# A change to a kernel

A Trainium2 kernel in raw Bass. Each change is traced through the code before it is run; then its result is given, and at the end why.

## The inputs

The reference program's inputs, by name, type and shape:

~~~text
x: float32 [64, 64, 16, 16]
L0_conv_gamma1: float32 [64]
L0_conv_beta1: float32 [64]
L0_conv_w1: float32 [64, 64, 3, 3]
L0_conv_gamma2: float32 [64]
L0_conv_beta2: float32 [64]
L0_conv_w2: float32 [64, 64, 3, 3]
L0_conv_pat: int32 [3, 3]
L0_ffn_router_w: float32 [8, 64]
L0_ffn_w1: float32 [8, 682, 64]
L0_ffn_w2: float32 [8, 64, 682]
L0_ffn_w3: float32 [8, 682, 64]
~~~

## The kernel

This version passes the check below. Parts that the changes do not touch are left out, as marked.

~~~python
from contextlib import ExitStack
import concourse.bass as bass
from concourse import mybir
ALU = mybir.AluOpType
ACT = mybir.ActivationFunctionType
AX = mybir.AxisListType
F32 = mybir.dt.float32
F32R = mybir.dt.float32r
BF16 = mybir.dt.bfloat16
I32 = mybir.dt.int32
RED_MAX = bass.bass_isa.ReduceOp.max
ROUND = 1.5 * 2.0 ** 23
LEVELS = 15.0
NOT_CHOSEN = -1e30
def conv_moe_kernel(nc, x, gamma1, beta1, w1, gamma2, beta2, w2, pat, router_w, ew1, ew2, ew3, out):
    N, C, H, W = x.shape
    E, HID, _ = ew1.shape
    HW = H * W
    HALF = N // 2
    S = 512
# ... lines 21 to 25 left out
    GP = 2 * GH
    TOK = N * HW
    TAPS = 9
    ROW = C + 2
    T = 512
    TH = T // 2
    REG = TOK + T
    DUMMY = E * REG
    SNAPS = (4, 6, 8, 10, 12, 14, NS)
    FULL = [(2 * TOK * n // NS - E * (T - 1)) // T // 2 * 2 for n in SNAPS]
    AHEAD = SNAPS[0] + 2
    NF = FULL[-1]
    NH = ((2 * TOK - NF * T) // TH + E - 1 + 1) // 2 * 2
    NT = NF + NH // 2
    NPAD = E * (TH // 128)
# ... lines 41 to 49 stand in the diff
    xs = nc.dram_tensor("expert_rows", [E * REG + TH, ROW], F32).ap()
    yout = nc.dram_tensor("result_rows", [2 * TOK, C], F32).ap()
    wsc = nc.dram_tensor("expert_w13", [E * 128, WST], F32).ap()
    w2sc = nc.dram_tensor("expert_w2", [E * 128, KT * C], F32).ap()
    with ExitStack() as ctx:
        def sb(name, shape, dt=F32):
            return ctx.enter_context(nc.sbuf_tensor(name, shape, dt))
        def sem(name):
            return ctx.enter_context(nc.semaphore(name))
        bank = [ctx.enter_context(nc.psum_tensor(f"bank{i}", [128, 512], F32)) for i in range(8)]
        ident = sb("ident", [128, 128])
        same_half = sb("same_half", [128, 128])
        pair = sb("pair", [128, 128])
        half_col = sb("half_col", [128, 2])
        fold = sb("fold", [128, C])
        before = sb("before", [128, 128], BF16)
# ... lines 66 to 72 left out
        pad_off = sb("pad_off", [128, TH // 128, E])
# ... lines 74 to 115 left out
        mm = sb("route_pref", [128, GP])
        oh = sb("one_hot", [128, 2, GP, E])
        chosen = sb("chosen", [128, GP + 1, E], BF16)
        pos = sb("positions", [128, GP + 1, E])
        base = sb("base", [128, E])
        bases = sb("base_by_pair", [128, NP, E])
        counts = sb("base_by_level", [128, LV, E])
        gate = sb("gates", [128, 2, NS, GH])
        gsum = sb("gate_sum", [128, NS, GH])
        tm = sb("tile_map_work", [128, 8, LV, E])
        run = sb("tile_map_sums", [128, 2, 2 * LV * E])
        th = sb("half_map_work", [128, 6, E])
        tcol = sb("tile_map_col", [128, 5])
        twide = sb("tile_map_wide", [128, 2, 128])
        expert_of = sb("tile_expert", [128, 2, 128])
        tmap = sb("tile_map", [1, 4, 128], I32)
# ... lines 132 to 146 stand in the diff
            n = 1
            for d in shape:
                n *= d
            v = cb[:, free[0]:free[0] + n]
            free[0] += n
            assert free[0] <= NS * S
            if len(shape) == 1:
                return v
            names = "abc"[:len(shape)]
            return v.rearrange(f"p ({' '.join(names)}) -> p {' '.join(names)}",
                               **{names[i]: shape[i] for i in range(1, len(shape))})
        xrow = [carve(4, ROW) for u in range(2)]
        hl = [carve(4, 2, C) for u in range(2)]
        sbuf = [carve(T) for u in range(3)]
        hbuf = [carve(T) for k in range(HT)] + [wide[:].rearrange("p g c -> p (g c)")[:, 0:T]]
        second = [carve(4) for u in range(2)]
        ysb = [carve(T) for u in range(2)]
# ... lines 164 to 170 stand in the diff
        small_in = sem("small_in")
        gb_in = sem("gamma_beta_in")
        const_p = sem("const_pool")
        const_v = sem("const_vector")
        zero_p = sem("zeroed_pool")
        p_step = sem("pool_step")
        v_step = sem("vector_step")
        cen_rdy = sem("centred_ready")
        sq_rdy = sem("squares_ready")
        var_rdy = sem("var_ready")
        sd_rdy = sem("sd_ready")
        rstd_rdy = sem("rstd_ready")
        bc_rdy = sem("rstd_spread_ready")
        y_rdy = sem("y_ready")
# ... lines 185 to 202 left out
        c1_rdy = sem("conv1_copied")
        x1_rdy = sem("x1_ready")
        x1_kept = sem("x1_kept")
        rT_rdy = sem("rows_turned")
        lg_rdy = sem("logits_ready")
        rn_rdy = sem("rows_normed")
        rs_rdy = sem("row_squares_ready")
        rsd_rdy = sem("row_sd_ready")
        ch_rdy = sem("chosen_ready")
        pos_rdy = sem("positions_ready")
        slot_rdy = sem("slots_ready")
        scat = [sem(f"row_scatter{u}") for u in range(2)]
        rr_rdy = sem("router_rows_centred")
        rT2 = sem("router_turned")
# ... lines 217 to 224 stand in the diff
        ex_rdy = sem("exp_ready")
        ex_go = sem("exp_go")
        dummy_out = sem("dummy_out")
        map_rdy = sem("map_cols_ready")
        mapT_rdy = sem("map_turned")
        tmap_rdy = sem("tile_map_ready")
        padi_rdy = sem("pad_slots_ready")
        pad_cp = sem("pad_slot_copied")
        pad_out = [sem(f"pad_out{u}") for u in range(2)]
        xr_in = [[sem(f"{n}_rows_in{u}") for u in range(2)] for n in ("tile", "second")]
        wt_in = [[sem(f"{n}_w_in{u}") for u in range(2)] for n in ("tile", "second")]
        split_rdy = sem("split_ready")
        xt_rdy = sem("xT_ready")
        xt_sb = sem("xT_copied")
        h1_rdy = sem("h1_ready")
        h3_rdy = sem("h3_ready")
# ... lines 241 to 256 left out
        def wait_apart(eng, sem_, value):
            eng.wait_ge(sem_, value)
            eng.sem_inc(passed, 1)
        def stripe(t, s):
            return t[:, bass.ds(s * S, S)]
# ... lines 262 to 301 left out
        h1_ps, h3_ps, y_ps = bank[0:3], bank[3:6], bank[6]
        turn_ps = bank[7]
        def w_bank(b):
            return bank[6 + b % 2]
# ... lines 306 to 308 left out
        def gate_of(k, p):
            return gate[:, k, bass.ds(2 * p, 2), :].rearrange("p a g -> p (a g)").unsqueeze(2).broadcast_to([128, GP, C])
# ... lines 311 to 313 left out
        def _(sp):
            for p in range(NP):
                if p >= 2:
                    sp.wait_ge(x_in[p % 2], 32 * (p // 2))
                for h in range(2):
                    sp.dma_start(xb[64 * h:64 * h + 64, 2 * S * p:2 * S * (p + 1)]
                                 .rearrange("c (i p) -> c i p", i=2 * IMG), xv[h, p]).then_inc(x_in[p % 2], 16)
                if p == 1:
                    for k, w in enumerate((w1, w2)):
                        sp.dma_start(wc[:, k, :], w.rearrange("o i a b -> o (i a b)")).then_inc(small_in, 16)
                    sp.dma_start(pati[:], pat.rearrange("a b -> (a b)").partition_broadcast(C)).then_inc(small_in, 16)
                    sp.dma_start(rw[:], router_w).then_inc(small_in, 16)
            for k, v in enumerate((gamma1, beta1, gamma2, beta2)):
                for h in range(2):
                    sp.dma_start(gb[64 * h:64 * h + 64, k:k + 1],
                                 v.rearrange("(c a) -> c a", a=1)).then_inc(gb_in, 16)
# ... lines 330 to 359 stand in the diff
            sp.wait_ge(w_out, 32 * E)
            def scattered(stripes):
                for u in range(2):
                    sp.wait_ge(scat[u], 16 * 2 * GH * (stripes // 2))
            def load_rows(j, u, two=0):
                sp.wait_ge(split_rdy, j + 1)
                n = T >> two
                for i in range(1 + two):
                    at = tmap[0:1, two, bass.ds(2 * j - 2 * NF + i if two else j, 1)]
                    src = sp.value_load(at, min_val=0, max_val=DUMMY if two else DUMMY - T)
                    sp.dma_start(xrow[u][:, 2 * i:2 * i + n // 128, :],
                                 xs[bass.ds(src, n), :].rearrange("(p g) c -> p g c", g=n // 128)
                                 ).then_inc(xr_in[i][u], 16)
            def load_weights(j, u, two=0, first=False):
                for i in range(1 + two):
# ... lines 375 to 382 stand in the diff
                                 ).then_inc(wt_in[i][u], 16)
            scattered(SNAPS[0])
            for u in range(2):
                load_rows(u, u)
                load_weights(u, u, first=True)
            for u in range(2):
                load_rows(2 + u, u)
            for level in range(LV):
                if level:
                    scattered(SNAPS[level])
                with sp.Fori(FULL[level - 1] // 2 - 1 if level else 1, FULL[level] // 2 - 1) as pair_:
                    j = 2 * pair_
                    for u in range(2):
                        load_weights(j + u, u)
                        load_rows(j + u + 2, u)
            sp.wait_ge(tmap_rdy, 2)
            for u in range(2):
                sp.wait_ge(pad_out[u], 16 * NPAD // 2)
            for u in range(2):
                load_weights(NF - 2 + u, u)
                load_rows(NF + u, u, two=1)
            with sp.Fori(NF // 2, NT // 2 - 1) as pair_:
                j = 2 * pair_
                for u in range(2):
                    load_weights(j + u, u, two=1)
                    load_rows(j + u + 2, u, two=1)
            for u in range(2):
                load_weights(NT - 2 + u, u, two=1)
            for u in range(2):
                sp.wait_ge(y_out[u], 64 * (NT // 2))
            def results(p, v):
                sp.wait_ge(fin_rdy, 2 * p + 2)
                for k in range(2):
                    sp.dma_start(yk[k][v].rearrange("q (i n) -> q i n", i=2),
                                 yout[bass.ds(p * 4 * S + k * TOK, 4 * S), :]
                                 .rearrange("(i q g) c -> q i (g c)", i=2, g=GH)).then_inc(yk_in[v], 16)
            with sp.Fori(0, NP // RING) as turn:
                for v in range(RING):
                    results(RING * turn + v, v)
            sp.wait_ge(o_out, 32 * NP)
        @block.gpsimd
        def _(pool):
# ... lines 425 to 428 left out
            made(nc.gpsimd.memset(ident[:], 0.0))
            made(nc.gpsimd.affine_select(out=ident[:], in_=ident[:], compare_op=ALU.not_equal, fill=1.0,
                                         base=0, pattern=[[-1, 128]], channel_multiplier=1))
            made(nc.gpsimd.tensor_copy(ident_bf[:], ident[:]))
# ... lines 433 to 441 left out
            iota(pad_off[:], [[128, TH // 128], [0, E]], 0, 1)
# ... lines 443 to 460 left out
            for k in range(2):
                for d in range(2):
                    ins = P.tensor_tensor(wdup[:, k, :, d, :], wc[:, k, :].rearrange("o (i t) -> o t i", t=TAPS),
                                          patf[:].unsqueeze(2).broadcast_to([C, TAPS, C]), ALU.mult)
# ... lines 465 to 468 left out
            def stage(s, u):
                wait_apart(pool, slot_rdy, s + 1)
                if not isinstance(s, int) or s >= 2:
                    wait_apart(pool, scat[u], (s - u) * 128)
                nc.gpsimd.tensor_copy(rows[u][:], rows_all[:, bass.ds(s, 1)].rearrange("p a g r -> p (a g r)"))
                nc.gpsimd.tensor_copy(slot[u][:], slot_all[:, bass.ds(s, 1)].rearrange("p a k -> p (a k)")
                                      ).then_inc(staged, 1)
                wait_apart(pool, staged, s + 1)
            def scatter(u, k, groups=range(GH)):
                for g in groups:
                    nc.gpsimd.indirect_dma_start(
                        xs, bass.IndirectOffsetOnAxis(ap=slot[u][:, k * GH + g:k * GH + g + 1], axis=0),
# ... lines 481 to 491 left out
            def scatter_y(j, u):
                wait_apart(pool, yr_sb, j + 3)
                for g in range(4):
                    nc.gpsimd.indirect_dma_start(
                        yout, bass.IndirectOffsetOnAxis(ap=destc[u][:, g:g + 1], axis=0),
                        yrow[u][:, g, :], None, bounds_check=2 * TOK - 1, oob_is_err=False
                    ).then_inc(y_out[u], 16)
            def scatter_pad(n, u):
                if not isinstance(n, int) or n >= 2:
                    pool.wait_ge(pad_out[u], (n - u) * 8)
                nc.gpsimd.tensor_copy(pads[u][:], padi_flat[:, bass.ds(n, 1)]).then_inc(pad_cp, 1)
                wait_apart(pool, pad_cp, n + 1)
                nc.gpsimd.indirect_dma_start(
                    xs, bass.IndirectOffsetOnAxis(ap=pads[u][:], axis=0),
# ... lines 506 to 512 left out
            assert AHEAD % 2 == 0
# ... lines 514 to 519 left out
            assert J1 < NF - 2
# ... lines 521 to 541 left out
        def _(act):
# ... lines 543 to 547 left out
            def square(p, v):
                for u in range(2):
# ... lines 550 to 554 left out
                    nc.scalar.activation(stripe(yb, s), cen_ps[v][u][:], ACT.Copy).then_inc(y_cen, 1)
# ... lines 556 to 563 left out
            def keep_conv1(s, u):
                act.wait_ge(cv_rdy, s + 3)
                nc.scalar.activation(stripe(cb, s), conv_ps[u][:], ACT.Copy).then_inc(c1_rdy, 1)
# ... lines 567 to 572 left out
            act.wait_ge(aff_rdy, 2)
            def squares(p):
                for u in range(2):
                    s = 2 * p + u
                    act.wait_ge(x1_rdy, s + 3)
                    nc.scalar.activation(stripe(xb, s), x1[u][:], ACT.Copy).then_inc(x1_kept, 1)
                for u in range(2):
                    act.wait_ge(rT_rdy, 2 * p + u + 1)
                    nc.scalar.activation(sq[:, u, :], rT_ps[u][:], ACT.Square).then_inc(rs_rdy, 1)
            def route(p, first=False, last=0):
                act.wait_ge(rsd_rdy, 2 * p + 1)
                nc.scalar.activation(st[:, 1, :], st[:, 0, :], ACT.Sqrt).then_inc(rsd_rdy, 1)
                if not last:
                    for u in range(2):
# ... lines 587 to 601 stand in the diff
            for s in range(4):
                affine(1, s, s % 2)
            squares(0)
            pairs(act, route)
            act.wait_ge(ex_go, 1)
            nc.scalar.activation(lg[:], lg[:], ACT.Exp).then_inc(ex_rdy, 1)
            nc.scalar.activation(top2[:], top2[:], ACT.Exp).then_inc(ex_rdy, 1)
            nc.scalar.activation(silu_first[:], half_col[:, 0:1], ACT.Silu)
            def silu(j, k):
                m = 128 if k < HT else HR
                act.wait_ge(h1_rdy, KT * j + k + 1)
# ... lines 613 to 621 stand in the diff
                nc.scalar.activation(ysb[u], y_ps[:], ACT.Copy).then_inc(y_sb, 1)
            def tile(j, u, two, first=False, last=0):
                if not first:
                    copy_y(j - 1, 1 - u)
                for k in range(KT):
                    silu(j, k)
                if last != 1:
                    copy_xT(j + 1, 1 - u)
            copy_xT(0, 0)
            tiles(act, tile)
            copy_y(NT - 1, 1)
            def store(p):
                act.wait_ge(o_rdy, 2 * p + 6)
                for h in range(2):
                    act.dma_start(outv[h, bass.ds(p, 1)].rearrange("a c i p -> (a c) i p"),
                                  xb[64 * h:64 * h + 64, bass.ds(2 * S * p, 2 * S)]
# ... lines 638 to 641 left out
        def _(dve):
            class Chain:
                base = 0
                def begin(self, n=0, per=0):
                    self.at, self.k, self.per = n, 0, per
                    return self
                def __call__(self, ins, *between):
                    self.k += 1
                    ins.then_inc(self.sem, 1)
                    for work in between:
                        work()
                    dve.wait_ge(self.sem, self.base + self.at * self.per + self.k)
                def end(self):
                    assert self.k == self.per, self.k
            def chain(name):
                c = Chain()
                c.sem = sem(name)
                return c
            V = nc.vector
            one = chain("vector_straight").begin()
            dve.sem_inc(o_rdy, 4)
            for s_ in (qp_rdy, x1_rdy, split_rdy, yr_sb):
                dve.sem_inc(s_, 2)
# ... lines 665 to 672 stand in the diff
            one(V.memset(same_half[:], 0.0))
            V.memset(same_half[0:64, 0:64], 1.0 / C)
            one(V.memset(same_half[64:128, 64:128], 1.0 / C))
            one(V.memset(half_col[:], 0.0))
            V.memset(half_col[0:64, 0:1], 1.0 / C)
            V.memset(half_col[64:128, 1:2], 1.0 / C)
            dve.wait_ge(const_p, 1)
            one(V.tensor_tensor(centre[:], ident[:], same_half[:], ALU.subtract))
            one(V.tensor_tensor(fold[:], ident[:, 0:C], ident[:, C:2 * C], ALU.add))
            for h in range(2):
                one(V.tensor_scalar(pair[:, C * h:C * h + C], fold[:], 0.5, None, ALU.mult))
            one(V.tensor_scalar(region[:], region[:], float(REG), None, ALU.mult))
            one(V.tensor_copy(base[:], region[:, 0, :]))
            V.tensor_copy(token[:], token0[:]).then_inc(const_v, 1)
# ... lines 687 to 692 left out
            def rstd(c, *between):
                var, sd_, r, w = (st[:, k] for k in range(4))
                fill = [(f,) for f in between] + [()] * (4 - len(between))
                c(V.reciprocal(r, sd_), *fill[0])
                c(V.tensor_tensor(w, var, r, ALU.mult), *fill[1])
                c(V.tensor_tensor(w, w, r, ALU.mult), *fill[2])
                c(V.tensor_scalar(w, w, -0.5, 1.5, ALU.mult, ALU.add), *fill[3])
                c(V.tensor_tensor(r, r, w, ALU.mult))
            ln = chain("vector_layernorm")
            def spread(p, v):
                c = ln.begin(p, 5)
# ... lines 704 to 706 left out
                rstd(c)
                dve.wait_ge(bc_rdy, 2 * p + 2)
                V.tensor_copy(wide[:], st[:, 2, :].unsqueeze(2).broadcast_to([128, GP, C])).then_inc(rstd_rdy, 1)
                c.end()
            def norm(p, v):
# ... lines 712 to 716 left out
                for u in range(2):
                    s = 2 * p + u
                    dve.wait_ge(y_rdy, s + 2)
                    V.bn_stats(bn[:, 0, bass.ds(s, 1), :].rearrange("p a n -> p (a n)"), stripe(yb, s))
# ... lines 721 to 723 left out
            V.memset(hbuf[HT], 0.0)
# ... lines 725 to 733 left out
            def batch_norm(l, of):
# ... lines 735 to 743 left out
                one(V.tensor_tensor(t[:, 0:1], m2_, t[:, 0:1], ALU.subtract))
# ... lines 745 to 754 left out
                V.scalar_tensor_tensor(aff[:, l, 1:2], gb[:, 2 * l + 1:2 * l + 2], LEVELS, t[:, 3:4],
                                       ALU.mult, ALU.subtract).then_inc(aff_rdy, 1)
# ... lines 757 to 770 left out
            def stats1(s, u):
                dve.wait_ge(c1_rdy, s + 3)
                c = b_chain.begin(s, 1)
                c(V.bn_stats(bn[:, 1, bass.ds(s, 1), :].rearrange("p a n -> p (a n)"), stripe(cb, s)))
# ... lines 775 to 777 left out
            pipelined(dve, lambda s, u: quantise(0, s, u),
                      lambda s, u: None if isinstance(s, int) and s == 0 else stats1(s - 1, 1 - u), NS)
            stats1(NS - 1, 1)
            batch_norm(1, 1.0 / (LEVELS * LEVELS))
            r_chain = chain("vector_route")
            def add_conv(p, u):
                s = 2 * p + u
                dve.wait_ge(cv_rdy, s + NS + 3)
                dve.wait_ge(x_res, NS)
                dve.wait_ge(x1_kept, s + 1)
                dve.wait_ge(lg_rdy, p + 1)
                V.scalar_tensor_tensor(x1[u][:], conv_ps[u][:], 1.0 / (LEVELS * LEVELS), stripe(xb, s),
                                       ALU.mult, ALU.add).then_inc(x1_rdy, 1)
            def of_pair(t, p):
                v = t[:, bass.ds(2 * p, 2)]
                return v.rearrange("p a g e -> p (a g) e") if len(t.shape) == 4 else v.rearrange("p a g -> p (a g)")
# ... lines 794 to 815 stand in the diff
                        ins = V.tensor_tensor(rows_s[:, :, 0:C], rT_ps[u][:].rearrange("p (g c) -> p g c", c=C),
                                              wideof(st[:, 2, GH * u:GH * u + GH], C), ALU.mult)
                        if u == 1:
                            ins.then_inc(rn_rdy, 1)
                    return work
# ... lines 821 to 833 stand in the diff
                c(V.tensor_reduce(m1[:], ra[:], AX.X, ALU.max), norm_rows(1))
                c(V.tensor_tensor(lgs, ra[:], wideof(m1[:], E), ALU.subtract),
                  lambda: V.tensor_copy(rows_p[:, :, C], token[:]))
                c(V.scalar_tensor_tensor(rb[:], lgs, 0.0, first_pref[:], ALU.is_equal, ALU.mult), next_conv[0])
                c(V.tensor_reduce(mm[:], rb[:], AX.X, ALU.max), next_conv[1])
                c(V.tensor_tensor(oh[:, 0], rb[:], wideof(mm[:], E), ALU.is_equal),
                  lambda: V.tensor_copy(rows_p[:, :, C + 1], mm[:]))
                c(V.scalar_tensor_tensor(ra[:], oh[:, 0], NOT_CHOSEN, lgs, ALU.mult, ALU.add), quant[0])
                c(V.tensor_reduce(m2, ra[:], AX.X, ALU.max), quant[1])
                c(V.tensor_tensor(rb[:], ra[:], wideof(m2, E), ALU.is_equal),
                  lambda: V.tensor_scalar(token[:], token[:], float(4 * S), None, ALU.add))
                c(V.tensor_tensor(rb[:], rb[:], first_pref[:], ALU.mult))
                c(V.tensor_reduce(mm[:], rb[:], AX.X, ALU.max))
                c(V.tensor_tensor(oh[:, 1], rb[:], wideof(mm[:], E), ALU.is_equal))
# ... lines 848 to 851 left out
                c(V.tensor_tensor(pos[:], pos_ps.rearrange("p (g e) -> p g e", e=E),
                                  base[:].unsqueeze(1).broadcast_to([128, GP + 1, E]), ALU.add))
                c(V.tensor_tensor(rk[:], oh[:], pos[:, 0:GP, :].unsqueeze(1).broadcast_to([128, 2, GP, E]), ALU.mult),
                  lambda: V.tensor_copy(base[:], pos[:, GP, :]),
                  lambda: V.tensor_copy(bases[:, bass.ds(p, 1)].rearrange("p a e -> p (a e)"), pos[:, GP, :]))
                c(V.tensor_reduce(slot_f[:], rk[:], AX.X, ALU.add))
                V.tensor_copy(slot_all[:, bass.ds(2 * p, 2)].rearrange("p i (k g) -> p k i g", k=2),
# ... lines 859 to 867 left out
            V.memset(mm[:], 0.0).then_inc(ex_go, 1)
            for level, n in enumerate(SNAPS):
                one(V.tensor_copy(counts[:, level, :], bases[:, n // 2 - 1, :]))
            tiles_of, begin, cnt, a, in_, tmp = (tm[:, k] for k in range(6))
            flat = lambda v: v.rearrange("p l e -> p (l e)")
            cum = tm[:, 6]
            for n in range(TH // 128):
                V.tensor_tensor(padf[:, n, :], pad_off[:, n, :], base[:], ALU.add)
            one(V.tensor_tensor(cnt, counts[:], region[:], ALU.subtract))
            V.tensor_copy(padi[:], padf[:]).then_inc(padi_rdy, 1)
            one(V.tensor_scalar(tmp, cnt, -(T / 2 - 0.5), 1.0 / T, ALU.add, ALU.mult))
            one(V.tensor_scalar(cum, tmp, ROUND, -ROUND, ALU.add, ALU.add))
            V.memset(begin[:, 0, :], 0.0)
            one(V.tensor_copy(begin[:, 1:LV, :], cum[:, 0:LV - 1, :]))
            one(V.tensor_tensor(tiles_of, cum, begin, ALU.subtract))
            Z = LV * E
            def less_before(out_, of):
# ... lines 885 to 891 left out
                one(V.tensor_tensor(out_, of, run[:, at, Z:Z + n], ALU.subtract))
            less_before(flat(tmp), flat(tiles_of))
            def place(a_, in_t, less_, n_of, start, rows_, reg, exps, col):
# ... lines 895 to 897 left out
                one(V.scalar_tensor_tensor(a_, a_, float(rows_), start, ALU.mult, ALU.add))
# ... lines 899 to 905 left out
            one(V.tensor_scalar(begin, begin, float(T), None, ALU.mult))
            place(flat(a), flat(in_), flat(tmp), flat(tiles_of), flat(begin), T, flat(region[:]),
                  flat(expert_no[:]), 0)
            V.tensor_copy(twide[:, 0, :], tcol[:, 2:3].broadcast_to([128, 128])).then_inc(map_rdy, 1)
# ... lines 910 to 915 left out
            one(V.tensor_tensor(first, first, tiles_of[:, LV - 1, :], ALU.min))
            one(V.scalar_tensor_tensor(first, first, float(T), begin[:, LV - 1, :], ALU.mult, ALU.add))
            one(V.tensor_tensor(rest, cnt[:, LV - 1, :], first, ALU.subtract))
            one(V.tensor_scalar(nh, rest, TH / 2 - 0.5, 1.0 / TH, ALU.add, ALU.mult))
            one(V.tensor_scalar(nh, nh, ROUND, -ROUND, ALU.add, ALU.add))
            less_before(less, nh)
            place(ah, inh, less, nh, first, TH, region[:, 0, :], expert_no[:, 0, :], 1)
            one(V.tensor_scalar(tcol[:, 4:5], tcol[:, 4:5], -float(DUMMY), float(DUMMY), ALU.mult, ALU.add))
            V.tensor_tensor(tcol[:, 1:2], tcol[:, 1:2], tcol[:, 4:5], ALU.add)
            V.tensor_copy(twide[:, 1, :], tcol[:, 3:4].broadcast_to([128, 128])).then_inc(map_rdy, 1)
            dve.wait_ge(mapT_rdy, 2)
            V.tensor_scalar(expert_of[:, 1, :], bank[5][:, 384:512], -1.0, float(E), ALU.mult, ALU.add)
            V.tensor_copy(tmap[:, 1, :], bank[5][0:1, 256:384])
# ... lines 929 to 935 stand in the diff
                if not isinstance(j, int) or j >= 2:
                    dve.wait_ge(xt_rdy, j - 1)
                xr = xrow[u][:, :, 0:C]
                n = 4 >> two
                for i in range(1 + two):
                    at = bass.ds(2 * j - 2 * NF + i if two else j, 1)
                    ins = V.tensor_scalar(second[u][:, n * i:n * i + n], xrow[u][:, n * i:n * i + n, C + 1],
                                          expert_of[:, two, at], float(TOK), ALU.not_equal, ALU.mult)
# ... lines 944 to 961 stand in the diff
                dve.wait_ge(ro_rdy, j + 3)
                if not isinstance(j, int) or j >= 2:
                    dve.wait_ge(y_out[u], (j - u) * 32)
                V.tensor_copy(destc[u][:], dest_all[:, bass.ds(j, 1), :].rearrange("p a g -> p (a g)"))
                V.tensor_reduce(yrow[u], turn_ps[:].rearrange("p (g h c) -> p g c h", g=4, h=2), AX.X, ALU.add
                                ).then_inc(yr_sb, 1)
            def tile(j, u, two, first=False, last=0):
                for k in range(KT):
                    hidden(j, u, k)
                    if k == 1 and not first:
                        rows_out(j - 1, 1 - u)
                if not last:
                    split(j + 2, u, two[2])
# ... lines 975 to 1010 left out
        def _(pe):
            mm = nc.tensor.matmul
# ... lines 1013 to 1019 left out
            def centred(p, v):
                for u in range(2):
                    s = 2 * p + u
                    pe.wait_ge(x_in[v], (p - v) * 16 + 32)
                    if not isinstance(p, int) or p >= 2:
                        pe.wait_ge(y_cen, s - 3)
                    mm(cen_ps[v][u][:], centre[:], stripe(xb, s), start=True, stop=True).then_inc(cen_rdy, 1)
            def var(p, v):
                pe.wait_ge(sq_rdy, 2 * p + 2)
                for g in range(2 * G):
                    ins = mm(var_ps[v][:, 2 * g:2 * g + 2],
# ... lines 1031 to 1033 left out
            def spread(p):
                pe.wait_ge(rstd_rdy, p + 1)
                for u in range(2):
                    if not isinstance(p, int) or p >= 1:
                        pe.wait_ge(y_rdy, 2 * p + u)
                    for g in range(G):
                        ins = mm(bc_ps[u][:, 128 * g:128 * g + 128],
                                 wide[:].rearrange("p g c -> p (g c)")[:, S * u + 128 * g:S * u + 128 * g + 128],
                                 ident[:], start=True, stop=True)
                    ins.then_inc(bc_rdy, 1)
            def step(p, v):
                if not isinstance(p, int) or p < NP - 2:
                    centred(p + 2, v)
                if not isinstance(p, int) or p < NP - 1:
# ... lines 1048 to 1068 left out
            nc.tensor.transpose(bank[7][:, 0:E], rwc[:].rearrange("e d c -> e (d c)"), ident[0:E, 0:E]).then_inc(rT2, 1)
            pe.wait_ge(wb_rdy, 2)
            def pair_up(l):
                pe.wait_ge(agg_rdy, l + 1)
                mm(bank[6][:, 0:2], pair[:], mv2[:, l, :], start=True, stop=True).then_inc(pr_rdy, 1)
            def conv(l, s, u):
# ... lines 1075 to 1079 left out
                for t in range(TAPS):
                    ky, kx = divmod(t, 3)
                    ins = mm(conv_ps[u][:], wblk[:, l, t, :], qpad[u][:, :, ky:ky + H, kx:kx + W],
# ... lines 1083 to 1088 left out
            def turn_rows(p):
                pe.wait_ge(rn_rdy, p + 1)
                for u in range(2):
                    pe.wait_ge(x1_rdy, 2 * p + u + 3)
                    for g in range(G):
                        ins = mm(rT_ps[u][:, 128 * g:128 * g + 128], x1[u][:, 128 * g:128 * g + 128],
                                 centre[:], start=True, stop=True)
                    ins.then_inc(rT_rdy, 1)
                for u in range(2):
                    for g in range(G):
                        ins = mm(lg_ps[:, 16 * (G * u + g):16 * (G * u + g) + 16], x1[u][:, 128 * g:128 * g + 128],
                                 rwt[:], start=True, stop=True)
                ins.then_inc(lg_rdy, 1)
            def conv_pair(p):
# ... lines 1103 to 1122 stand in the diff
                if last != 1:
                    turn_rows(p + 1)
                pe.wait_ge(ch_rdy, p + 2)
                mm(pos_ps, before[:], chosen[:].rearrange("p g e -> p (g e)"), start=True, stop=False)
                for g in range(GP):
                    n = GP - g
                    ins = mm(pos_ps[:, E * (g + 1):E * (GP + 1)].rearrange("p (g e) -> p g e", e=E), ones_bf[:],
                             chosen[:, g, :].unsqueeze(1).broadcast_to([128, n, E]), start=False, stop=g == GP - 1)
                ins.then_inc(pos_rdy, 1)
                if not last:
                    conv_pair(p + 2)
            conv_pair(0)
            turn_rows(0)
            conv_pair(1)
            pairs(pe, route)
            for i in range(2):
                pe.wait_ge(map_rdy, i + 1)
                mm(bank[5][0:1, 256 * i:256 * i + 128], tcol[:, i:i + 1], ident[:], start=True, stop=True)
                mm(bank[5][:, 256 * i + 128:256 * i + 256], twide[:, i, :], ident[:], start=True, stop=True
                   ).then_inc(mapT_rdy, 1)
            def turn(j, u, first=False):
                pe.wait_ge(split_rdy, j + 3)
                if not first:
                    pe.wait_ge(yr_sb, j + 1)
                for g in range(4):
                    ins = nc.tensor.transpose(turn_ps[:, 128 * g:128 * g + 128],
                                              hl[u][:, g, :, :].rearrange("p d c -> p (d c)"), ident[:])
                ins.then_inc(xt_rdy, 1)
            def up(j, u, k, two=0):
                n = KT * j + k
                if k == 0:
                    pe.wait_ge(wt_in[0][u], (j - u) * 16 + 32)
                    if two:
# ... lines 1156 to 1172 stand in the diff
                wait_apart(pe, mul_rdy, KT * j + k + 5)
                for e in range(1 + two):
                    rows_ = slice(TH * e, TH * e + (T >> two))
                    for i in range(k, k + 2):
                        h = 64 * (i % 2)
                        ins = mm(y_ps[h:h + 64, rows_], w2buf[e][u][:, i, :], hbuf[i][:, rows_],
                                 start=i < 2 and e == 0, stop=i >= KT - 2 and e == two)
                ins.then_inc(w2_rdy, 1)
            def rows_out(j, u, last=False):
                pe.wait_ge(y_sb, j + 2)
                if not last:
                    pe.wait_ge(xt_sb, j + 2)
                else:
                    pe.wait_ge(yr_sb, j + 2)
                for g in range(4):
                    ins = nc.tensor.transpose(turn_ps[:, 128 * g:128 * g + 128], ysb[u][:, 128 * g:128 * g + 128],
                                              ident[:])
                ins.then_inc(ro_rdy, 1)
            def tile(j, u, two, first=False, last=0):
                for k in range(KT):
                    up(j, u, k, two[0])
# ... lines 1194 to 1197 left out
                for k in range(0, KT, 2):
                    down(j, u, k, two[0])
# ... lines 1200 to 1202 left out
            def turn_back(p, v):
                pe.wait_ge(g1_rdy, p + 1)
                pe.wait_ge(o_rdy, 2 * p + 2)
                for u in range(2):
                    for g in range(G):
                        ins = nc.tensor.transpose(fin_ps[v % 2][u][:, 128 * g:128 * g + 128],
                                                  yk[0][v][:, S * u + 128 * g:S * u + 128 * g + 128], ident[:])
# ... lines 1210 to 1215 left out
def kernel(**inputs):
# ... lines 1217 to 1222 left out
    for name in _INS:
        a = np.ascontiguousarray(inputs[name])
        arrays[f"in_{name}"] = a
        args.append(nc.dram_tensor(f"in_{name}", a.shape, mb.dt.from_np(a.dtype), kind="ExternalInput").ap())
    shape = inputs['x'].shape
    args.append(nc.dram_tensor("out_0", shape, mb.dt.from_np(np.dtype("float32")), kind="ExternalOutput").ap())
# ... lines 1229 to 1231 left out
~~~

## The check

Each version is built for the chip and then run in the instruction-level simulator with its race detector on. The run must end, and the outputs must be finite and agree with the reference within bounds. A version can fail by a data race, a semaphore race, a deadlock, NaN or inf, wrong values, a read of memory that it has not written, or a refusal by the build. The simulator fills memory that was never written with NaN and refuses most reads of bytes that still belong to an earlier tile.

## Change 1, to the kernel above

~~~diff
--- before.py
+++ after.py
@@ -41,9 +41,8 @@
     HT = HID // 128
     HR = HID - HT * 128
     KT = HT + 1
-    WST = (2 * HT + 1) * 128
+    WST = KT * 128
     LV = len(SNAPS)
-    TAIL3 = 64
     assert NS == 16 and C == 64 and E == 8 and KT == 6 and HR <= 64 and NT % 2 == 0 and NPAD % 4 == 0
     xv = x.rearrange("(h p i) c a b -> h p c i (a b)", h=2, i=2 * IMG)
     outv = out.rearrange("(h p i) c a b -> h p c i (a b)", h=2, i=2 * IMG)
@@ -132,15 +131,14 @@
         padf = sb("pad_slot_f", [128, TH // 128, E])
         padi = sb("pad_slot", [128, TH // 128, E], I32)
         pads = [sb(f"pad_now{u}", [128, 1], I32) for u in range(2)]
-        wr = sb("w13_rows", [128, 2, HT, C])
-        wt = sb("w13_tail", [128, C])
+        wr = sb("w13_rows", [128, HT, 2, C])
+        wt = sb("w13_tail", [HR, 2, C])
         wr2 = sb("w2_rows", [C, HID])
-        wsp = sb("w13_split", [128, 2 * HT + 1, 2, C], F32R)
-        wstk = sb("w13_stacked", [128, WST], F32R)
+        wstk = sb("w13_stacked", [128, WST])
         w2s = sb("w2_stacked", [128, KT, C])
-        wbuf = [[sb(f"w13_{u}", [128, WST], F32R)[:, :] for u in range(2)]]
+        wbuf = [[sb(f"w13_{u}", [128, WST])[:, :] for u in range(2)]]
         w2buf = [[sb(f"w2_{u}", [128, KT, C])[:, :, :] for u in range(2)]]
-        wbuf.append([wsp[:, :, :, :].rearrange("p t d c -> p (t d c)"), wstk[:, :]])
+        wbuf.append([sb("w13_second", [128, WST])[:, :], wstk[:, :]])
         w2buf.append([yb[:, u * KT * C:(u + 1) * KT * C].rearrange("p (k c) -> p k c", k=KT) for u in range(2)])
         free = [0]
         def carve(*shape):
@@ -164,7 +162,7 @@
         yrow = [carve(4, C) for u in range(2)]
         dest_all = sb("dest_all", [128, NT, 4], I32)
         destc = [sb(f"dest_now{u}", [128, 4], I32) for u in range(2)]
-        xT = [[sb(f"xT_{p}_{u}", [128, T], F32R) for u in range(2)] for p in ("hi_lo", "lo_hi")]
+        xT = [sb(f"xT_{u}", [128, T]) for u in range(2)]
         RING = 4
         yk = [[yb[:, (RING * k + v) * GP * C:(RING * k + v + 1) * GP * C] for v in range(RING)] for k in range(2)]
         x_in = [sem(f"x_in{u}") for u in range(2)]
@@ -217,8 +215,6 @@
         rwt_rdy = sem("router_T_ready")
         w_in = sem("w13_in")
         w2_in = sem("w2_in")
-        w_zero = sem("w_zeroed")
-        ws_rdy = sem("w_split_ready")
         wt_ps = sem("w_turned")
         wt_sb = sem("w_stacked")
         w_out = sem("w_out")
@@ -330,30 +326,29 @@
             sp.wait_ge(const_v, 1)
             sp.dma_start(xs[DUMMY:DUMMY + TH, :].rearrange("(p g) c -> p g c", g=2),
                          pad_rows[:]).then_inc(dummy_out, 16)
-            sp.wait_ge(w_zero, 1)
             def weights_in(e):
                 for k, w in enumerate((ew1, ew3)):
                     we = w.rearrange("e h c -> e (h c)")
-                    sp.dma_start(wr[:, k, :, :].rearrange("p t c -> p (t c)"),
-                                 we[bass.ds(e, 1), 0:HT * 128 * C].rearrange("a (p n) -> (a p) n", p=128)
+                    sp.dma_start(wr[:, :, k, :],
+                                 we[bass.ds(e, 1), 0:HT * 128 * C].rearrange("a (p t c) -> (a p) t c", p=128, t=HT)
                                  ).then_inc(w_in, 16)
-                    sp.dma_start(wt[TAIL3 * k:TAIL3 * k + HR, :],
+                    sp.dma_start(wt[:, k, :],
                                  we[bass.ds(e, 1), HT * 128 * C:HID * C].rearrange("a (p n) -> (a p) n", p=HR)
                                  ).then_inc(w_in, 16)
             def weights2_in(e):
                 sp.dma_start(wr2[:], ew2[bass.ds(e, 1), :, :].rearrange("a c h -> (a c) h")).then_inc(w2_in, 16)
             def weights_out(e):
-                sp.dma_start(wsc[bass.ds(e * 128, 128), :], wstk[:].bitcast(F32)).then_inc(w_out, 16)
+                sp.dma_start(wsc[bass.ds(e * 128, 128), :], wstk[:]).then_inc(w_out, 16)
                 sp.dma_start(w2sc[bass.ds(e * 128, 128), :], w2s[:].rearrange("p k c -> p (k c)")).then_inc(w_out, 16)
             weights_in(0)
             weights2_in(0)
             with sp.Fori(0, E - 1) as e:
-                sp.wait_ge(ws_rdy, 2 * e + 2)
+                sp.wait_ge(wt_ps, 3 * e + 2)
                 weights_in(e + 1)
-                sp.wait_ge(wt_sb, 4 * e + 4)
+                sp.wait_ge(wt_sb, 3 * e + 3)
                 weights2_in(e + 1)
                 weights_out(e)
-            sp.wait_ge(wt_sb, 4 * E)
+            sp.wait_ge(wt_sb, 3 * E)
             weights_out(E - 1)
             sp.wait_ge(dummy_out, 16)
             sp.wait_ge(tmap_rdy, 1)
@@ -375,8 +370,8 @@
                     at = tmap[0:1, 2 + two, bass.ds(2 * j - 2 * NF + i if two else j, 1)]
                     exp = sp.value_load(at, min_val=0, max_val=(E - 1) * 128)
                     if not first and i == 0:
-                        sp.wait_ge(h1_rdy, KT * j - KT)
-                    sp.dma_start(wbuf[i][u].bitcast(F32), wsc[bass.ds(exp, 128), :]).then_inc(wt_in[i][u], 16)
+                        sp.wait_ge(h3_rdy, KT * j - KT)
+                    sp.dma_start(wbuf[i][u], wsc[bass.ds(exp, 128), :]).then_inc(wt_in[i][u], 16)
                     if not first and i == 0:
                         sp.wait_ge(w2_rdy, KT // 2 * j - KT // 2 + 2)
                     sp.dma_start(w2buf[i][u].rearrange("p k c -> p (k c)"), w2sc[bass.ds(exp, 128), :]
@@ -587,15 +582,15 @@
                         affine(1, 2 * p + 4 + u, u)
                 if not first:
                     wait_apart(act, w_out, 32 * p)
-                for b in range(3):
-                    n = min(512, WST - 512 * b)
-                    act.wait_ge(wt_ps, 4 * p + b + 1)
+                for b in range(2):
+                    n = min(512, HID - 512 * b)
+                    act.wait_ge(wt_ps, 3 * p + b + 1)
                     nc.scalar.activation(wstk[:, 512 * b:512 * b + n], w_bank(b)[:, 0:n],
                                          ACT.Copy).then_inc(wt_sb, 1)
-                act.wait_ge(wt_ps, 4 * p + 4)
-                nc.scalar.activation(w2s[:, 0:HT, :].rearrange("p k c -> p (k c)"), w_bank(3)[:, 0:HT * C],
+                act.wait_ge(wt_ps, 3 * p + 3)
+                nc.scalar.activation(w2s[:, 0:HT, :].rearrange("p k c -> p (k c)"), w_bank(2)[:, 0:HT * C],
                                      ACT.Copy)
-                nc.scalar.activation(w2s[0:HR, HT, :], w_bank(3)[0:HR, HT * C:KT * C],
+                nc.scalar.activation(w2s[0:HR, HT, :], w_bank(2)[0:HR, HT * C:KT * C],
                                      ACT.Copy).then_inc(wt_sb, 1)
                 if last != 1:
                     squares(p + 1)
@@ -613,9 +608,7 @@
                 nc.scalar.activation(sbuf[k % 3][0:m, :], h1_ps[k % 3][0:m, :], ACT.Silu).then_inc(silu_rdy, 1)
             def copy_xT(j, u):
                 act.wait_ge(xt_rdy, j + 1)
-                nc.scalar.activation(xT[0][u][:], turn_ps[:], ACT.Copy)
-                nc.scalar.activation(xT[1][u][0:C, :], turn_ps[C:2 * C, :], ACT.Copy)
-                nc.scalar.activation(xT[1][u][C:2 * C, :], turn_ps[0:C, :], ACT.Copy).then_inc(xt_sb, 1)
+                nc.scalar.activation(xT[u][:], turn_ps[:], ACT.Copy).then_inc(xt_sb, 1)
             def copy_y(j, u):
                 act.wait_ge(w2_rdy, KT // 2 * j + KT // 2 + 2)
                 act.wait_ge(ro_rdy, j + 1)
@@ -665,8 +658,8 @@
             dve.sem_inc(mul_rdy, 3)
             for s_ in (rn_rdy, ch_rdy, y_rdy):
                 dve.sem_inc(s_, 1)
-            V.memset(wt[:], 0.0)
-            V.memset(w2s[:], 0.0).then_inc(w_zero, 1)
+            V.memset(w2s[:], 0.0)
+            V.memset(wstk[:], 0.0)
             V.memset(run[:], 0.0)
             one(V.memset(pad_rows[:], 0.0))
             one(V.memset(pad_rows[:, :, C:C + 1], float(1 << 20)))
@@ -794,22 +787,8 @@
             def route(p, first=False, last=0):
                 c = r_chain.begin(p, 21)
                 wideof = lambda a, n: a.unsqueeze(2).broadcast_to([128, a.shape[1], n])
-                wr_ = wr[:].rearrange("p k t c -> p (k t) c")
                 rows_p = of_pair(rows_all, p)
                 lgs, m2 = of_pair(lg, p), of_pair(top2, p)
-                def high():
-                    dve.wait_ge(w_in, 64 * p + 64)
-                    V.tensor_copy(wsp[:, 0:2 * HT, 0, :], wr_)
-                    V.tensor_copy(wsp[:, 2 * HT, 0, :], wt[:]).then_inc(ws_rdy, 1)
-                def low(n):
-                    def work():
-                        dve.wait_ge(ws_rdy, 2 * p + 1)
-                        a = slice(4 * n, min(4 * n + 4, 2 * HT))
-                        ins = V.tensor_tensor(wsp[:, a, 1, :], wr_[:, a], wsp[:, a, 0, :].bitcast(F32), ALU.subtract)
-                        if 4 * n + 4 >= 2 * HT:
-                            V.tensor_tensor(wsp[:, 2 * HT, 1, :], wt[:], wsp[:, 2 * HT, 0, :].bitcast(F32), ALU.subtract
-                                            ).then_inc(ws_rdy, 1)
-                    return work
                 def norm_rows(u):
                     def work():
                         rows_s = rows_all[:, bass.ds(2 * p + u, 1)].rearrange("p a g r -> p (a g) r")
@@ -821,13 +800,11 @@
                 next_conv = [lambda u=u: add_conv(p + 1, u) if last != 1 else None for u in range(2)]
                 quant = [lambda f=f, u=u: f(1, 2 * p + 4 + u, u) if not last else None
                          for f in (quant_round, quant_pad) for u in range(2)]
-                assert 2 * HT <= 12
                 dve.wait_ge(rs_rdy, 2 * p + 2)
                 c(V.tensor_reduce(st[:, 0], sq[:].rearrange("p u (g c) -> p (u g) c", c=C), AX.X, ALU.add))
                 V.tensor_scalar(st[:, 0], st[:, 0], 1.0 / C, 1e-5, ALU.mult, ALU.add).then_inc(rsd_rdy, 1)
-                high()
                 dve.wait_ge(rsd_rdy, 2 * p + 2)
-                rstd(c, low(0), low(1), low(2))
+                rstd(c)
                 dve.wait_ge(lg_rdy, p + 2)
                 c(V.tensor_tensor(ra[:], lg_ps.rearrange("p (g e) -> p g e", e=E), wideof(st[:, 2], E), ALU.mult),
                   norm_rows(0))
@@ -929,7 +906,7 @@
             V.tensor_scalar(tmap[:, 3, :], bank[5][0:1, 384:512], 128.0, None, ALU.mult).then_inc(tmap_rdy, 1)
             d_chain = chain("vector_split")
             def split(j, u, two=0):
-                c = d_chain.begin(j, 2)
+                c = d_chain.begin(j, 1)
                 dve.wait_ge(xr_in[0][u], (j - u) * 8 + 16)
                 if two:
                     dve.wait_ge(xr_in[1][u], (j - NF - u) * 8 + 16)
@@ -944,18 +921,14 @@
                 c(ins)
                 V.tensor_tensor(dest_all[:, bass.ds(j, 1), :].rearrange("p a g -> p (a g)"), second[u][:],
                                 xrow[u][:, :, C], ALU.add)
-                c(V.tensor_copy(hl[u][:, :, 0, :].bitcast(F32R), xr))
-                V.tensor_tensor(hl[u][:, :, 1, :], xr, hl[u][:, :, 0, :], ALU.subtract).then_inc(split_rdy, 1)
+                V.tensor_copy(hl[u], xr.unsqueeze(2).broadcast_to([128, 4, 2, C])).then_inc(split_rdy, 1)
                 c.end()
             def hidden(j, u, k):
                 n = KT * j + k
                 m = 128 if k < HT else HR
                 dve.wait_ge(silu_rdy, n + 1)
-                if k < HT:
-                    dve.wait_ge(h3_rdy, HT * j + k + 1)
-                    h3 = h3_ps[k % 3][:]
-                else:
-                    h3 = h1_ps[k % 3][TAIL3:TAIL3 + HR, :]
+                dve.wait_ge(h3_rdy, n + 1)
+                h3 = h3_ps[k % 3][0:m, :]
                 dve.wait_ge(w2_rdy, KT // 2 * j + k // 2)
                 V.tensor_tensor(hbuf[k][0:m, :], sbuf[k % 3][0:m, :], h3, ALU.mult).then_inc(mul_rdy, 1)
             def rows_out(j, u):
@@ -1103,20 +1076,21 @@
                 for u in range(2):
                     conv(1, 2 * p + u, u)
             def stack_weights(p):
-                pe.wait_ge(ws_rdy, 2 * p + 2)
-                for b in range(3):
-                    if b == 2:
-                        pe.wait_ge(wt_sb, 4 * p + 1)
-                    for t in range(4 * b, min(4 * b + 4, 2 * HT + 1)):
-                        ins = nc.tensor.transpose(w_bank(b)[:, 128 * (t % 4):128 * (t % 4) + 128],
-                                                  wsp[:, t, :, :].bitcast(F32).rearrange("p d c -> p (d c)"), ident[:])
-                    ins.then_inc(wt_ps, 1)
+                pe.wait_ge(w_in, 64 * p + 64)
+                if not isinstance(p, int) or p >= 1:
+                    pe.wait_ge(wt_sb, 3 * p)
+                for t in range(HT):
+                    ins = nc.tensor.transpose(w_bank(t // 4)[:, 128 * (t % 4):128 * (t % 4) + 128], wr[:, t, :, :].rearrange("p k c -> p (k c)"), ident[:])
+                    if t == 3:
+                        ins.then_inc(wt_ps, 1)
+                nc.tensor.transpose(w_bank(1)[:, 128:128 + HR], wt[:].rearrange("p k c -> p (k c)"),
+                                    ident[0:HR, 0:HR]).then_inc(wt_ps, 1)
                 pe.wait_ge(w2_in, 16 * p + 16)
-                wait_apart(pe, wt_sb, 4 * p + 2)
+                wait_apart(pe, wt_sb, 3 * p + 1)
                 w2v = wr2[:, 0:HT * 128].rearrange("c (p t) -> c t p", t=HT)
                 for t in range(HT):
-                    nc.tensor.transpose(w_bank(3)[:, C * t:C * t + C], w2v[:, t, :], ident[0:C, 0:C])
-                nc.tensor.transpose(w_bank(3)[0:HR, C * HT:C * KT], wr2[:, HT * 128:HID],
+                    nc.tensor.transpose(w_bank(2)[:, C * t:C * t + C], w2v[:, t, :], ident[0:C, 0:C])
+                nc.tensor.transpose(w_bank(2)[0:HR, C * HT:C * KT], wr2[:, HT * 128:HID],
                                     ident[0:C, 0:C]).then_inc(wt_ps, 1)
             def route(p, first=False, last=0):
                 stack_weights(p)
@@ -1156,17 +1130,13 @@
                         pe.wait_ge(wt_in[1][u], (j - NF - u) * 16 + 32)
                     pe.wait_ge(xt_sb, j + 1)
                 pe.wait_ge(mul_rdy, n + 1)
-                if k < HT:
-                    parts = ((h1_ps, k, h1_rdy), (h3_ps, HT + k, h3_rdy))
-                else:
-                    parts = ((h1_ps, 2 * HT, h1_rdy),)
-                for ps, c, rdy in parts:
-                    for i in range(1 + two):
-                        rows_ = slice(TH * i, TH * i + (T >> two))
-                        for p in range(2):
-                            ins = mm(ps[k % 3][:, rows_], wbuf[i][u][:, 128 * c:128 * c + 128], xT[p][u][:, rows_],
-                                     start=p == 0, stop=p == 1)
-                    ins.then_inc(rdy, 1)
+                for i in range(1 + two):
+                    rows_ = slice(TH * i, TH * i + (T >> two))
+                    for ps, h, rdy in ((h1_ps, 0, h1_rdy), (h3_ps, C, h3_rdy)):
+                        ins = mm(ps[k % 3][:, rows_], wbuf[i][u][h:h + C, 128 * k:128 * k + 128], xT[u][h:h + C, rows_],
+                                 start=True, stop=True)
+                        if i == two:
+                            ins.then_inc(rdy, 1)
             def down(j, u, k, two=0):
                 if k == 0:
                     pe.wait_ge(y_sb, j + 1)
~~~

### Trace

1. Hunks, in order.
 - `WST` becomes `KT * 128` = 768; `TAIL3` goes.
 - `wr` becomes [128,HT,2,C], `wt` [HR,2,C]; `wsp` goes; `wstk` and `wbuf` become F32; `w13_second` is new.
 - `xT` is one F32 tile per parity.
 - Semaphores `w_zero` and `ws_rdy` go.
 - SP: new load patterns; waits on `wt_ps` 3e+2 and `wt_sb` 3e+3, 3E; `load_weights` waits on `h3_rdy`.
 - ACT: two weight copies plus the w2 copy; one `xT` copy.
 - DVE: memsets `w2s` and `wstk`; `high`/`low` go; `split` is a broadcast copy with chain length 1; `hidden` reads `h3_ps` for every k.
 - PE: `stack_weights` transposes `wr` and `wt` directly into banks 6 and 7, then w2 into bank 6; `up` uses K=64 halves.

2. Layout. The asserts give HT=5, KT=6, HR<=64. `"a (p t c) -> (a p) t c"` puts hidden row 5p+t at partition p, slot t. `wr[:, t, :, :]` is 128 contiguous floats, w1 then w3, so the transpose puts w1 on partitions 0-63 and w3 on 64-127 at column 128t+p. `w2v` uses `"c (p t) -> c t p"`, the same hidden order. The tail goes to bank 7 columns 128..128+HR. ACT copies 512 columns from bank 6 and HID-512 = 128+HR from bank 7, landing at 512..HID. The columns agree with `128 * k`.

3. Are columns HID..767 of `wstk` ever unwritten? They are stored by `weights_out` and read by `up` at k=5. `V.memset(wstk[:], 0.0)` fills them. The ordering once went through `w_zero`; now DVE issues the memset before `one(V.memset(pad_rows[:], 0.0))`, whose wait follows on the FIFO vector queue. ACT reaches its first `wstk` write only after `act.wait_ge(rsd_rdy, 2 * p + 1)`, raised by DVE in `route`. SP's store waits on ACT's `wt_sb`. The memset precedes both, and the same path covers the padding rows of `w2s`.

4. `wt` lost its memset. Both k slices of all HR rows are loaded, and the transpose reads exactly [HR,128] against `ident[0:HR, 0:HR]`. No unwritten byte is read, and SP no longer needs `w_zero`, since nothing else writes `wr` or `wt`.

5. Counts of `wt_ps`: t=3 gives 3p+1, the tail 3p+2, w2 3p+3. ACT waits on 3p+1, 3p+2 and 3p+3 and posts `wt_sb` 3p+1, 3p+2, 3p+3.
 - p=0: PE writes banks 6 and 7, then waits for `wt_sb` 1 before w2 overwrites bank 6.
 - p=3: it waits for 9, so p=2's copies are out, and for 10 before w2.
 - p=7: it waits for 21 and 22; the final `wt_sb` is 24 = 3E.
 The banks are guarded each round.

6. `w_in`: four DMAs of 16 give 64 per expert; PE waits for 64p+64. `weights_in(e+1)` is issued after `wt_ps` 3e+2, which follows that wait and every read of `wr` and `wt`. No later increment can fill the earlier wait. `weights2_in(e+1)` follows `wt_sb` 3e+3, hence all reads of `wr2`. ACT's rewrite of `wstk` waits for `w_out` 32p.

7. The removed `ws_rdy` wait also ordered PE after DVE at p=0. Can PE now write bank 6 while DVE still reads the `pair_up(1)` result there? PE runs `turn_rows(0)` first, which waits for `x1_rdy` 3 and 4; with two pre-increments these come from `add_conv(0)`, after `batch_norm(1)`. Bank 7 held the router transpose; its copy became `rwt`, which the logits matmuls of `turn_rows(0)` read. The wait for `rwt` is among lines left out, but it must precede that read and so also precedes `stack_weights(0)`.

8. Could a cycle arise? At route p, PE needs `w_in` (SP, after round p-1's `wt_ps` 3p-1) and `wt_sb` 3p (ACT, round p-1). Neither depends on later PE work. PE then waits for 3p+1, which the ACT copy gives after `rsd_rdy` from DVE; DVE needs `rs_rdy` from `squares(p)`, fed by the earlier `turn_rows(p)`. DVE has lost a wait and gained none here.

9. Chain lengths. `rstd(c)` still makes five calls with an empty fill, so 21 stands. `split` now calls `c` once, for `ins`, and begins with 1; `end` asserts equality. `second` is written before the `dest_all` add by that wait. The broadcast copy has shape [128,4,2,64] on both sides. `hl[u]` is protected by `xt_rdy` j-1, and the `split_rdy` increment sits after every read of `xrow`.

10. Transposing `hl` gives x on both partition halves of `turn_ps`, and one copy fills `xT[u]`. `copy_xT(j+1, 1-u)` runs after `silu(j, 5)`, hence after all matmuls of tile j-1 that read that buffer.

11. `up`: operands start at partitions 0 and 64 on both sides, legal row tiles. The Trainium skill warns that different row tiles must not write one PSUM bank together. Low halves write banks 0-2 and high halves 3-5, also with two=1, where i=0 and i=1 of a kind share both bank and row tile. Each matmul is a complete group, so the bit clearing by i=1's start loses nothing: columns 0:256 are already final data.

12. `h3_rdy` rises once per `up`, at i==two, so after n it is n+1; `hidden` waits for n+1. At k=5 it reads `h3_ps[2][0:HR]`, bank 5, while silu reads bank 2. Reuse distance is three, with `mul_rdy` n+1 and three pre-increments: n=3 needs 4, meaning hidden(0) is done. Tile 1's k=2 (n=8) needs 9, meaning hidden(5) is done. For j=2 SP waits for `h3_rdy` 6, all of tile 0; for j=NT-1 it waits for 6(NT-2), all of tile NT-3. h3 is the last matmul of each `up`, and matmuls complete in order, so `wbuf` is free.

13. Entry to the tile phase: bank 7 is written by `turn(0)` after `split_rdy` 3, which follows `xr_in`, issued after `w_out` 32E, which follows `wt_sb` 24. `wstk` as `wbuf[1][1]` is reloaded after the same wait. Bank 5's map values are read by DVE before the split of tile 0. Memory shrinks: `wsp` freed 5632 bytes, `w13_second` takes 3072, and the other weight buffers and `xT` are smaller.

14. Values: full F32 products replace the split F32R ones, so accuracy should not fall. hbuf rows HR..127 remain zero from `V.memset(hbuf[HT], 0.0)`.

15. No fault was found. The riskiest new access is PE writing banks 6 and 7 without the former DVE handshake; `pe.wait_ge(wt_sb, 3 * p)` closes it in the loop and `pe.wait_ge(x1_rdy, 2 * p + u + 3)` at entry. What remains open is any use of a removed name in unseen lines. The forecast is a pass.

Verdict before the run: it passes the check (chance of passing: 86 in 100).

### Result

The version passed the check. It also gave the right result on a Trainium2 chip.

## Why change 1 passed

A near version failed with a data race:

~~~text
RaceCondition: Single-core race (core 0)
WRITE(w13_0) without proper synchronization with prior op READ(w13_0) which is PE instruction #833, but this WRITE is only synchronized with PE instructions through #832. The current op is SDMA packets on HWDGE queue of SP (qSPDynamicHW) engines 0,1,2,3,4,5,6,7,8,9,10,11,12,13,14,15 (#93 on engine 0).
Prior Instruction I-5772 :  PE Matmult out=[dt.float32@bank5_set:[[512, 42], [1, 512]]] in=[dt.float32@xT_0_set+32768:[[512, 64], [1, 512]], dt.float32@w13_0_set+44288:[[682, 64], [1, 42]]] start_tensor_calc=True stop_tensor_calc=True tile_size=(64, 64) tile_position=(64, 0)  update:S[h3_ready]++1
[cut]
~~~

From that version to this one:

~~~diff
--- before.py
+++ after.py
@@ -42,5 +42,5 @@
     HR = HID - HT * 128
     KT = HT + 1
-    WST = HID
+    WST = KT * 128
     LV = len(SNAPS)
     assert NS == 16 and C == 64 and E == 8 and KT == 6 and HR <= 64 and NT % 2 == 0 and NPAD % 4 == 0
@@ -371,5 +371,5 @@
                     exp = sp.value_load(at, min_val=0, max_val=(E - 1) * 128)
                     if not first and i == 0:
-                        sp.wait_ge(h1_rdy, KT * j - KT)
+                        sp.wait_ge(h3_rdy, KT * j - KT)
                     sp.dma_start(wbuf[i][u], wsc[bass.ds(exp, 128), :]).then_inc(wt_in[i][u], 16)
                     if not first and i == 0:
@@ -584,5 +584,5 @@
                     wait_apart(act, w_out, 32 * p)
                 for b in range(2):
-                    n = min(512, WST - 512 * b)
+                    n = min(512, HID - 512 * b)
                     act.wait_ge(wt_ps, 3 * p + b + 1)
                     nc.scalar.activation(wstk[:, 512 * b:512 * b + n], w_bank(b)[:, 0:n],
@@ -660,4 +660,5 @@
                 dve.sem_inc(s_, 1)
             V.memset(w2s[:], 0.0)
+            V.memset(wstk[:], 0.0)
             V.memset(run[:], 0.0)
             one(V.memset(pad_rows[:], 0.0))
@@ -1130,9 +1131,8 @@
                     pe.wait_ge(xt_sb, j + 1)
                 pe.wait_ge(mul_rdy, n + 1)
-                m = 128 if k < HT else HR
                 for i in range(1 + two):
                     rows_ = slice(TH * i, TH * i + (T >> two))
                     for ps, h, rdy in ((h1_ps, 0, h1_rdy), (h3_ps, C, h3_rdy)):
-                        ins = mm(ps[k % 3][0:m, rows_], wbuf[i][u][h:h + C, 128 * k:128 * k + m], xT[u][h:h + C, rows_],
+                        ins = mm(ps[k % 3][:, rows_], wbuf[i][u][h:h + C, 128 * k:128 * k + 128], xT[u][h:h + C, rows_],
                                  start=True, stop=True)
                         if i == two:
~~~

The change could most easily have broken at the refill of `wbuf`. In the kernel before the change, the k=HT pass ran only `((h1_ps, 2 * HT, h1_rdy),)`. A tile's last reader of `wbuf` therefore raised `h1_rdy`, and `sp.wait_ge(h1_rdy, KT * j - KT)` covered it. Now every k issues the `h1_ps` matmul and then the `h3_ps` matmul, so the last reader raises `h3_rdy`.

The new wait `sp.wait_ge(h3_rdy, KT * j - KT)` follows it. For j=2 it needs 6, which is all six `up` passes of tile 0. For any j it covers tile j-2, the previous user of that buffer. The tensor-engine page of the Trainium skill says matmuls complete in program order, so the h1 readers are covered too.

The near version kept `h1_rdy`. Its message names the pair: an SP DMA writing `w13_0` against PE #833 reading it, with synchronization only through #832. #833 raises `h3_ready`, sits at `tile_position=(64, 0)` and reads 42 columns, so it is the k=5 h3 matmul; #832 is likely the h1 matmul before it. The deciding rule, from the message, is that the wait must reach the buffer's last reader. The code shows which semaphore that reader raises.

The trace in hindsight. The forecast was right. Step 12 decided it: `h3_rdy` 6 for j=2, and "h3 is the last matmul of each `up`", both recounted as true. Step 15 nevertheless ranked banks 6 and 7 as the riskiest access, while the near failure lay at the `wbuf` refill.

Step 13 is false in "the other weight buffers and `xT` are smaller": `wt` grows from 256 to 512 bytes per partition, and `wr` stays at 2560. The total still shrinks.

Step 7 rested on a left-out wait for `rwt`. The pass settles, for the simulator, that doubt and step 15's about removed names in unseen lines; the chip result was given separately.

To carry over. When a change adds or reorders the matmuls that read a buffer, check that the wait before the buffer's DMA refill reaches the new last reader, as one on the semaphore it raises does here, and recount its value.
